# Moving the hidden-row transposes of tiles 5 to 7 and half of tile 7's x transpose from the tensor engine to the SP transpose queue, with new homes in qT

A Trainium2 kernel in raw Bass, reviewed for correctness before it was run.

## The reference

~~~python
import numpy as np
import jax
import jax.numpy as jnp
def _softmax(x, axis=-1):
    return jax.nn.softmax(x, axis=axis)
def _gelu(x):
    return jax.nn.gelu(x, approximate=True)
def _silu(x):
    return jax.nn.silu(x)
def _sigmoid(x):
    return jax.nn.sigmoid(x)
def _layernorm(x, axis=-1, eps=1e-05):
    m = jnp.mean(x, axis=axis, keepdims=True)
    v = jnp.var(x, axis=axis, keepdims=True)
    return (x - m) / jnp.sqrt(v + eps)
def _scatter_add(tgt, idx, src, axis=0):
    return tgt.at[idx].add(src)
def _segment_sum(src, seg, n):
    return jax.ops.segment_sum(src, seg, n)
kernel_name = 'mk_flamingo_gated_d1_seqx_r2_026acd'
def setup_inputs(seed: int=0):
    np.random.seed(seed)
    _w = jnp.asarray
    def _rec_inputs():
        import jax
        import jax.numpy as jnp
        _rk = jax.random.key(seed)
        x = -0.000125 + 0.9999 * jax.random.normal(jax.random.fold_in(_rk, 1), (2, 1024, 2048), jnp.float32)
        _lenS = 1024 - jax.random.randint(jax.random.fold_in(_rk, 7), (2,), 0, max(1, 1024 // 4) + 1, jnp.int32)
        _lenS2 = 2048 - jax.random.randint(jax.random.fold_in(_rk, 8), (2,), 0, max(1, 2048 // 4) + 1, jnp.int32)
        _ctx_4096P = jax.random.normal(jax.random.fold_in(_rk, 11), (2, 16, 2048), jnp.float32)
        _ctx_4096c = jax.random.dirichlet(jax.random.fold_in(_rk, 511), 0.3 * jnp.ones((16,), jnp.float32), (2, 2048))
        _ctx_4096t = jnp.einsum('bsk,bkd->bsd', _ctx_4096c, _ctx_4096P)
        _ctx_4096t = _ctx_4096t * jax.lax.rsqrt(jnp.mean(jnp.square(_ctx_4096t)) + 1e-12) * 0.953939
        ctx_4096 = -5.72187e-05 + 0.999849 * (_ctx_4096t + 0.3 * jax.random.normal(jax.random.fold_in(_rk, 611), (2, 2048, 2048), jnp.float32))
        _g = jax.random.normal(jax.random.fold_in(_rk, 9001), (2, 1), jnp.float32)
        _g = jnp.sign(_g) * jnp.maximum(jnp.abs(_g), 1.0) + (_g == 0) * 1.0
        g_xattn = _g[0]
        g_ffn = _g[1]
        return (x, ctx_4096, g_xattn, g_ffn)
    x, ctx_4096, g_xattn, g_ffn = _rec_inputs()
    def _L0_xattn_setup():
        import jax, jax.numpy as jnp
        import numpy as np
        QMIN = 0.0
        QMAX = 255.0
        def fake_quant(x, scale, zp):
            s = scale.reshape(())
            z = zp.reshape(())
            q = jnp.clip(jnp.round(x / s + z), QMIN, QMAX)
            return (q - z) * s
        key = jax.random.key(seed)
        k1, k2 = jax.random.split(key)
        B, M, K, N = (4, 1024, 2048, 2048)
        x1 = jax.random.normal(k1, (B, M, K), dtype=jnp.float32)
        x2 = jax.random.normal(k2, (B, K, N), dtype=jnp.float32)
        x1_scale = jnp.full((1,), 8.0 / 255.0, dtype=jnp.float32)
        x1_zp = jnp.full((1,), 128.0, dtype=jnp.float32)
        x2_scale = jnp.full((1,), 8.0 / 255.0, dtype=jnp.float32)
        x2_zp = jnp.full((1,), 128.0, dtype=jnp.float32)
        return {'x1': x1, 'x2': x2, 'x1_scale': x1_scale, 'x1_zp': x1_zp, 'x2_scale': x2_scale, 'x2_zp': x2_zp}
    _L0_xattn_all = _L0_xattn_setup()
    _L0_xattn_in = {k: v for k, v in _L0_xattn_all.items() if k in ('x1_scale', 'x1_zp', 'x2_scale', 'x2_zp')}
    del _L0_xattn_all
    def _L0_ffn_setup():
        import jax, jax.numpy as jnp
        import numpy as np
        OUT, IN, RANK = (2048, 2048, 512)
        B, T = (4, 2048)
        key = jax.random.key(seed)
        kx, ku, ks, kv = jax.random.split(key, 4)
        x = jax.random.normal(kx, (B, T, IN), dtype=jnp.float32)
        U = jax.random.normal(ku, (OUT, RANK), dtype=jnp.float32) / np.sqrt(OUT)
        S = jax.random.uniform(ks, (RANK,), dtype=jnp.float32, minval=0.1, maxval=10.0)
        S = jnp.sort(S)[::-1]
        V = jax.random.normal(kv, (IN, RANK), dtype=jnp.float32) / np.sqrt(IN)
        return {'x': x, 'U': U, 'S': S, 'V': V}
    _L0_ffn_all = _L0_ffn_setup()
    _L0_ffn_in = {k: v for k, v in _L0_ffn_all.items() if k in ('U', 'S', 'V')}
    del _L0_ffn_all
    return {'x': x, 'ctx_4096': ctx_4096, 'g_xattn': g_xattn, 'g_ffn': g_ffn, 'L0_xattn_x1_scale': _L0_xattn_in['x1_scale'], 'L0_xattn_x1_zp': _L0_xattn_in['x1_zp'], 'L0_xattn_x2_scale': _L0_xattn_in['x2_scale'], 'L0_xattn_x2_zp': _L0_xattn_in['x2_zp'], 'L0_ffn_U': _L0_ffn_in['U'], 'L0_ffn_S': _L0_ffn_in['S'], 'L0_ffn_V': _L0_ffn_in['V']}
def reference(x, ctx_4096, g_xattn, g_ffn, L0_xattn_x1_scale, L0_xattn_x1_zp, L0_xattn_x2_scale, L0_xattn_x2_zp, L0_ffn_U, L0_ffn_S, L0_ffn_V):
    import jax
    import jax.numpy as jnp
    def _L0_xattn_ref(x1, x2, x1_scale, x1_zp, x2_scale, x2_zp):
        import jax, jax.numpy as jnp
        import numpy as np
        QMIN = 0.0
        QMAX = 255.0
        def fake_quant(x, scale, zp):
            s = scale.reshape(())
            z = zp.reshape(())
            q = jnp.clip(jnp.round(x / s + z), QMIN, QMAX)
            return (q - z) * s
        q1 = fake_quant(x1, x1_scale, x1_zp)
        q2 = fake_quant(x2, x2_scale, x2_zp)
        return jnp.matmul(q1, q2)
    def _L0_ffn_ref(x, U, S, V):
        import jax, jax.numpy as jnp
        import numpy as np
        OUT, IN, RANK = (2048, 2048, 512)
        B, T = (4, 2048)
        weight = U * S[None, :] @ V.T
        return jnp.einsum('bti,oi->bto', x, weight)
    x = x + jnp.tanh(g_xattn[0]) * _L0_xattn_ref(_layernorm(x, axis=-1), ctx_4096, L0_xattn_x1_scale, L0_xattn_x1_zp, L0_xattn_x2_scale, L0_xattn_x2_zp)
    x = x + jnp.tanh(g_ffn[0]) * _L0_ffn_ref(_layernorm(x, axis=-1), L0_ffn_U, L0_ffn_S, L0_ffn_V)
    return x
_drawn_inputs = setup_inputs
def setup_inputs(seed=0):
    import zlib
    import numpy as np
    out = dict(_drawn_inputs(seed))
    spreads = {}
    factors = {}
    for name, (base, spread) in spreads.items():
        noise = np.random.default_rng([zlib.crc32(name.encode()), seed]).standard_normal(out[name].shape)
        drawn = base * np.exp(spread * noise) if base else spread * noise
        out[name] = jnp.asarray(drawn.astype(out[name].dtype))
    for name, factor in factors.items():
        out[name] = (out[name] * factor).astype(out[name].dtype)
    return out
~~~

## The kernel before

This version passed the check below.

Parts that the change does not touch are left out, as marked.

~~~python
import concourse.bass as bass
from concourse import mybir
from contextlib import ExitStack
def gated_block_program(nc, x, ctx_in, params, U_t, S, V, out):
    f32, bf16, f16 = mybir.dt.float32, mybir.dt.bfloat16, mybir.dt.float16
    i32, u8 = mybir.dt.int32, mybir.dt.uint8
    ALU, ACT, AX = mybir.AluOpType, mybir.ActivationFunctionType, mybir.AxisListType
    P = 128
    NB, SEQ, D = x.shape
    RANK = V.shape[1]
    KT = D // P
    RT = RANK // P
    W = 512
    HW = 1024
    NQ = D // W
    TB = SEQ // P
    NT = NB * TB
    CK = 2
    CQ = KT // CK
    CB = NQ * CQ
    R = 4
    G = 3
    NST = 10
    CG = 4
    GW = P // CG
    H_PE = (5, 6, 7)
    X_PE = TB - 1
    NU8 = 8
    EPS = 1e-5
    MAGIC = 1.5 * 2.0 ** 23
    XS = 2.0 ** 9
    WS = 2.0 ** 14
    HS = 2.0 ** -15
    x_rows = x.rearrange("b s d -> (b s) d")
    out_rows = out.rearrange("b s d -> (b s) d")
# ... lines 36 to 39 left out
    with es:
        def sb(name, shape, dt):
            return es.enter_context(nc.sbuf_tensor(name, shape, dt))
        def sem(name):
            return es.enter_context(nc.semaphore(name))
# ... lines 45 to 73 left out
        bank = [es.enter_context(nc.psum_tensor(f"bank{i}", [P, W], f32)) for i in range(8)]
        hs, hT = hbuf[:, 0, :, :], hbuf[:, 1, :, :]
        x_u8 = qn[:, HW:D].bitcast(u8)
        s_all = corr[:, 3 * W:3 * W + RANK]
        v_raw = u_hl[:, :, :, :, :].rearrange("p n r a w -> p (n r) (a w)").bitcast(f32)
        junk = hT.rearrange("p k w -> p (k w)").bitcast(bf16)
        flat2 = lambda a: a.rearrange("p a w -> p (a w)")
        v_room = v_hl[:, :, :, :].rearrange("p k a w -> p k (a w)").bitcast(f32)
        q2_room = q2[:, :, :, :].rearrange("p n k w -> p n (k w)").bitcast(f32)\
            .rearrange("p n (s a w) -> p n s a w", s=4, a=CK)
        stages = [v_room[:, CK * i:CK * i + CK, :] for i in range(8)] + [stage[:, i, :, :] for i in range(2)]
        xT_q = lambda g: xT[:, g, :, :, :].rearrange("p a k w -> p (a k) w").bitcast(bf16)
        q_in = {0: qT[:, 1, :, :], 1: xT_q(0), 2: xT_q(1)}
        qT_of = lambda t: q_in[t] if t < G else qT[:, (t + 1) % 2, :, :]
        hT_of = lambda u: hT if u < NT - 1 else qT[:, 1, 0:2 * RT, :].bitcast(f16)
        u_homes = [(qn[:, :].bitcast(f32), flat2(qT[:, 1, :, :]).bitcast(f32)),
                   (flat2(v_raw[:, 3 * NQ:3 * NQ + 2, :]), flat2(v_raw[:, 3 * NQ + 2:KT, :])),
                   (flat2(stage[:, 0, :, :]), flat2(stage[:, 1, :, :])),
                   (flat2(u8r[:, 0:4, :]).bitcast(f32), flat2(u8r[:, 4:8, :]).bitcast(f32))]
        u_half = lambda n, i: u_homes[n][i]
        u_raw = lambda n, r: u_homes[n][r // 2][:, r % 2 * W:(r % 2 + 1) * W]
        (C_R1, C_R2, C_C1, C_C2, C_NC1, C_NC2, _, C_F2, C_TG1, C_TG2, C_AF1, C_AF2, C_A, C_AFF,
         C_SMAX, C_SMIN, C_TV, C_EPS, C_WARM) = [const[:, i:i + 1] for i in range(19)]
        C_R, C_C, C_NC, C_F, C_TG, C_AF = [const[:, i:i + 2] for i in range(0, 12, 2)]
        P_S1, P_S2, P_Z1, P_Z2 = [par[:, i:i + 1] for i in range(4)]
        P_S, P_Z, P_G, s_col = par[:, 0:2], par[:, 2:4], par[:, 4:6], par[:, 6:6 + RT]
        par_in = sem("par_in")
        x_in = [[sem(f"x_in{i}_{n}") for n in range(NQ)] for i in range(R)]
        s_in = sem("s_in")
        stage_in = [sem(f"stage_in{i}") for i in range(NST)]
        room_in = [sem(f"room_in{i}") for i in range(4)]
        spare_in = {k: sem(f"spare_in_{k}") for k in ("xn", "qn", "corr0", "corr1")}
        v_in = [sem(f"v_in{i}") for i in range(CQ)]
        u_in = [sem(f"u_in{n}") for n in range(NQ)]
        qT_in = sem("qT_in")
        xT_in = [sem(f"xT_in{g}") for g in range(2)]
        hT_in = sem("hT_in")
        hT_written = sem("hT_written")
        hT_copied = sem("hT_copied")
        xT_written = sem("xT_written")
        xT_copied = sem("xT_copied")
        ident_free = sem("ident_free")
        y_stored = [[sem(f"y_stored{i}_{n}") for n in range(NQ)] for i in range(R)]
        setup_ready = sem("setup_ready")
        ident_ready = sem("ident_ready")
        tanh_ready = sem("tanh_ready")
        small = sem("small")
        ratio_ready = sem("ratio_ready")
# ... lines 122 to 168 left out
        MIXED = [(6, 0), (6, 1), (7, 0), (6, 2), (6, 3), (7, 1), (7, 2), (7, 3)]
        unit = lambda t, n: G * n + t if t < G else 6 * NQ + MIXED.index((t, n)) if t in (6, 7) else NQ * t + n
        part_count = lambda t, h=1: 2 * t + h + 1 if t < G else 2 * G + t - G + 1
        WHOLE = (27, 31)
        POOL_WHOLE = (1, 2, 3, 4, 5)
        on_dve = lambda c: c in WHOLE or CQ <= c < CB and c % 2 == 1
        act_u8 = lambda c: c + 1 - sum(i <= c for i in WHOLE + POOL_WHOLE)
        dve_count = lambda c: sum(on_dve(i) for i in range(c + 1))
        pool_count = lambda c: c + 1 - dve_count(c)
        unit_bank = lambda t, n: bank[4 * (n % 2) + t] if t < G else bank[(unit(t, n) - NQ * G) % 3]
        colsum_bank = lambda b, n: bank[4 * (n % 2) + 3] if b == 0 else bank[n]
        h_bank = lambda u: bank[3 + u % 2]
        x_dma = lambda u: u + 1 - (u > X_PE)
        x_bank = lambda g, half: bank[(2 * g + half) % 3]
        h_dma = lambda u: u + 1 - sum(v <= u for v in H_PE)
        ident_h = ident_b[:, :].bitcast(f16)
        y_bank = lambda i: bank[5 + i % 3]
        part_hi = lambda n: corr[:, n * W:n * W + W // 2].bitcast(f16)
        part_lo = lambda n: corr[:, n * W + W // 2:(n + 1) * W].bitcast(f16)
        chunk = lambda c: (c // CB, c % CB // CQ, c % CQ)
        q2_chunk = lambda c: flat2(q2[:, c % CB // CQ, CK * (c % CQ):CK * (c % CQ) + CK, :])
        KORD = [[12, 13, 14, 15, 8, 9, 10, 11], [0, 1, 2, 3, 4, 5, 6, 7]]
        VORD = [k // 2 for g in KORD for k in g[::2]]
        VP = KT // 2
        GROUPS = ((0, 1), (1, NQ + 1))
        xhalf = lambda t, g: ring[:, t % R, (1 - g) * HW:(2 - g) * HW]
        S1_END = lambda t: unit(t, NQ - 1) + 1
        stage0, stage1 = stages[8:10]
        room = [q2_room[:, 3, i, :, :] for i in range(4)]
# ... lines 198 to 201 left out
        PLACES = {"stage0": (stage0, stage_in[8]), "stage1": (stage1, stage_in[9]),
# ... lines 203 to 206 left out
        ORDER = ["stage0", "stage1"] * 5 + ["xn", "qn", "corr0", "corr1", "stage0", "stage1", "qn", "corr0", "corr1",
# ... lines 208 to 212 left out
        XN_CHUNK = CB + ORDER.index("xn")
        QN_CHUNK, CORR_CHUNK = used["qn"], max(used["corr0"], used["corr1"])
        LANDED = {c: 16 * sum(SPOT[i][1] is SPOT[c][1] for i in range(c + 1)) for c in range(2 * CB)}
        NEXT = {SPOT[c][2]: c for c in range(CB, 2 * CB) if SPOT[c][2] is not None}
        block = es.enter_context(nc.Block())
        @block.gpsimd
        def _(pool):
            def op2(c):
                b, n, i = chunk(c)
                if c in POOL_WHOLE:
                    pool.wait_ge(SPOT[c][1], LANDED[c])
                    nc.gpsimd.tensor_scalar(u8r[:, c % NU8, :], flat2(SPOT[c][0]), C_R2, P_Z2, ALU.mult, ALU.add)\
                        .then_inc(ctx_u8_pool, 1)
                    pool.wait_ge(ctx_u8_pool, POOL_WHOLE.index(c) + 1)
                else:
                    pool.wait_ge(ctx_u8, act_u8(c))
                if c == 0:
                    pool.wait_ge(centre_ready, 1)
                if b > 0:
                    pool.wait_ge(s1_done, unit(TB * b - 1, n) + 1)
                nc.gpsimd.tensor_scalar(q2_chunk(c), u8r[:, c % NU8, :], C_NC2, 1.0, ALU.add, ALU.mult)\
                    .then_inc(q2_pool, 1)
# ... lines 235 to 238 left out
            def pre(t, n):
                pool.wait_ge(x1_row, t + 1)
                pool.wait_ge(corr_ready, NQ * (t // TB) + n + 1)
                nc.gpsimd.tensor_tensor(xq(t, n), xq(t, n), corr[:, n * W:(n + 1) * W], ALU.add).then_inc(x1_pre, 1)
            nc.gpsimd.memset(ident_b[:, :], 0.0).then_inc(setup_ready, 1)
# ... lines 244 to 247 left out
            nc.gpsimd.affine_select(out=ident_b[:, :], in_=ident_b[:, :], compare_op=ALU.not_equal, fill=1.0,
                                    base=0, pattern=[[-1, P]], channel_multiplier=1).then_inc(ident_ready, 1)
            nc.gpsimd.memset(ones_h[:, :], 4.0 / GW).then_inc(setup_ready, 1)
            for c in range(CQ):
# ... lines 252 to 262 left out
            for t in range(G, NT):
# ... lines 264 to 266 left out
                if t == G:
                    pool.wait_ge(t_written, 2 * G)
                    nc.gpsimd.memset(ident_h, 0.0).then_inc(ident_free, 1)
                    pool.wait_ge(ident_free, 1)
                    nc.gpsimd.affine_select(out=ident_h, in_=ident_h, compare_op=ALU.not_equal, fill=1.0, base=0,
                                            pattern=[[-1, P]], channel_multiplier=1).then_inc(ident_ready, 1)
                if t not in (6, 7):
                    pre_row(t)
# ... lines 275 to 282 left out
        def _(sp):
# ... lines 284 to 287 left out
            def load_chunk(c):
                b, n, i = chunk(c)
                if c >= NST and c - NST in WHOLE:
                    sp.wait_ge(ctx_u8_dve, WHOLE.index(c - NST) + 1)
                elif c >= NST and c - NST in POOL_WHOLE:
                    sp.wait_ge(ctx_u8_pool, POOL_WHOLE.index(c - NST) + 1)
                elif c >= NST:
                    sp.wait_ge(ctx_u8, act_u8(c - NST))
                sp.dma_start(SPOT[c][0], ctx_k[b, :, CK * i:CK * i + CK, n * W:(n + 1) * W]).then_inc(SPOT[c][1], 16)
            def load_v(j):
                sp.dma_start(v_raw[:, 2 * j:2 * j + 2, :], V_k[:, 2 * j:2 * j + 2, :]).then_inc(v_in[j], 16)
            def q_transpose(t):
                sp.wait_ge(qn_ready, part_count(t))
                if t > G:
                    sp.wait_ge(s1_done, S1_END(t - 2 if t > G + 1 else 0))
                sp.dma_start_transpose(qT_of(t), qn[:, :]).then_inc(qT_in, 16)
            def x_transpose_half(u, g):
                sp.wait_ge(xs_hi, 2 * u + g + 1)
                sp.wait_ge(xs_lo, 2 * u + g + 1)
                if u >= 1:
                    sp.wait_ge(mm3_half, 2 * (u - 1) + g + 1)
                else:
                    sp.wait_ge(s1_done, S1_END(G - 1))
                sp.dma_start_transpose(xT[:, g, :, :, :].rearrange("p a k w -> p (a k) w"),
                                       flat2(xs[:, g, :, :])).then_inc(xT_in[g], 16)
            def x_transpose(u):
                x_transpose_half(u, 0)
                x_transpose_half(u, 1)
            def h_transpose(u):
                sp.wait_ge(h_hi, u + 1)
                sp.wait_ge(h_lo, u + 1)
                if u == 0:
                    sp.wait_ge(sq_done, 16)
                if u == NT - 1:
                    sp.wait_ge(s1_done, S1_END(NT - 2))
                elif u >= 1:
                    sp.wait_ge(y_done, NQ * u)
                sp.dma_start_transpose(hT_of(u), hs.rearrange("p k w -> p (k w)")).then_inc(hT_in, 16)
            def store(u, n):
                if NQ * u + n == NQ * NT - 1:
                    for h in range(2):
                        o = n * W + h * W // 2
                        sp.wait_ge(y_ready, NQ * NT + h)
                        sp.dma_start(out_rows[u * P:(u + 1) * P, o:o + W // 2], ring[:, u % R, o:o + W // 2])\
                            .then_inc(y_stored[u % R][n], 16)
                    return
# ... lines 334 to 353 left out
            def u_load(n):
                if n == 0:
                    sp.wait_ge(qT_in, 16)
                    sp.wait_ge(s1_done, S1_END(0))
                elif n == 1:
                    sp.wait_ge(split_lo, 2)
# ... lines 360 to 415 left out
            for n in range(NQ):
                store(3, n)
            q_transpose(6)
            for n in range(NQ):
                load_x(7, n)
            x_transpose_half(5, 0)
            x_transpose_half(5, 1)
            h_transpose(4)
            q_transpose(7)
            x_transpose(6)
            for n in range(NQ):
                store(4, n)
            for n in range(NQ):
                load_x(8, n)
            turn(5, False)
            q_transpose(8)
            turn(6, False)
            q_transpose(9)
            turn(7, False)
            q_transpose(10)
            x_transpose(8)
            x_transpose(9)
            h_transpose(8)
            for u in range(TB, NT - 2):
                if u + 3 < NT:
                    q_transpose(u + 3)
                x_transpose(u + 2)
                turn(u)
            h_transpose(NT - 1)
            turn(NT - 2, False)
            turn(NT - 1, False)
            for i in range(R):
                for n in range(NQ):
                    sp.wait_ge(y_stored[i][n], 16 * (NT // R + (i == R - 1 and n == NQ - 1)))
        @block.tensor
        def _(pe):
            def q_pieces(t, h):
# ... lines 453 to 456 left out
                for k in range(8):
                    mm = nc.tensor.transpose(dst[:, k * P:(k + 1) * P], qn[:, (8 * h + k) * P:(8 * h + k + 1) * P],
                                             ident_b[:, :])
                mm.then_inc(t_written, 1)
            def need_chunk(c):
                if on_dve(c):
# ... lines 463 to 465 left out
            def colsum(b, n, k0=0, k1=KT):
                if k0 == 0 and b == 0 and n >= 2:
                    pe.wait_ge(corr_ready, n - 1)
                if k0 == 0 and b > 0:
                    if n < NQ - 1:
                        pe.wait_ge(x1_ready, S1_END(TB - 1))
                    else:
                        pe.wait_ge(h_hi, TB - 1)
                        pe.wait_ge(h_lo, TB - 1)
                for k in range(k0, k1):
                    if k % CK == 0:
# ... lines 477 to 484 left out
                if k1 == KT:
                    mm.then_inc(colsum_done, 1)
            def colsum_total(n):
                pe.wait_ge(setup_ready, 5)
# ... lines 489 to 493 left out
            def s1_part(t, n, k0=0, k1=KT):
                i = unit(t, n)
                if k0 == 0:
                    if t < G:
                        if n == 0:
                            pe.wait_ge(t_read, 2 * t + 1)
                        if n >= 2:
                            pe.wait_ge(x1_ready, unit(t, n - 2) + 1)
                    else:
                        if n == 0:
                            pe.wait_ge(qT_in, 16 * (t - G + 1))
                        if i < NQ * G + 3:
                            pe.wait_ge(x1_ready, unit(i - NQ * G, 2) + 1)
                        else:
                            pe.wait_ge(x1_ready, i - 2)
                        if t == TB and n == 0:
                            pe.wait_ge(corr_ready, 2 * NQ - 1)
# ... lines 511 to 515 left out
                if k1 == KT:
                    mm.then_inc(s1_done, 1)
            def s1(t):
                for n in range(NQ):
                    s1_part(t, n)
            def mm3(u):
                if u == 0:
                    pe.wait_ge(corr_ready, NQ - 1)
                elif u == 1:
                    pe.wait_ge(x1_ready, unit(0, NQ - 1) + 1)
                    pe.wait_ge(norm_ready, 1)
                else:
                    pe.wait_ge(h_hi, u - 1)
                    pe.wait_ge(h_lo, u - 1)
                if u - 2 in H_PE:
                    pe.wait_ge(hT_copied, H_PE.index(u - 2) + 1)
                if u == TB:
                    pe.wait_ge(corr_ready, 2 * NQ)
                for g in range(2):
                    if u == X_PE:
                        pe.wait_ge(xT_copied, 2 * g + 2)
                    else:
                        pe.wait_ge(xT_in[g], 16 * x_dma(u))
                    for a, k in enumerate(KORD[g]):
                        if u == 0 and a % 2 == 0:
                            pe.wait_ge(split_hi, VORD.index(k // 2) + 1)
                        for half in range(2):
                            nc.tensor.matmul(h_bank(u)[:, :], xT[:, g, half, k % 8, :], v_hl[:, k, 0, :],
                                             start=(g == 0 and a == 0 and half == 0), stop=False)
                    for a, k in enumerate(KORD[g]):
                        if u == 0 and a % 2 == 0:
                            pe.wait_ge(split_lo, VORD.index(k // 2) + 1)
                        mm = nc.tensor.matmul(h_bank(u)[:, :], xT[:, g, 0, k % 8, :], v_hl[:, k, 1, :],
                                              start=False, stop=(g == 1 and a == 7))
                    mm.then_inc(mm3_half, 1)
            def x_pieces(g):
                pe.wait_ge(xs_hi, 2 * X_PE + g + 1)
                pe.wait_ge(xs_lo, 2 * X_PE + g + 1)
                for half in range(2):
                    if 2 * g + half < 3:
                        pe.wait_ge(x1_ready, S1_END(TB - 1) - (2, 1, 0)[2 * g + half])
                    else:
                        pe.wait_ge(xT_copied, 1)
                    dst = x_bank(g, half)[:, :].bitcast(f16)
                    for k in range(8):
                        mm = nc.tensor.transpose(dst[:, k * P:(k + 1) * P], xs[:, g, half, k * P:(k + 1) * P], ident_h)
                    mm.then_inc(xT_written, 1)
            def h_pieces(u):
                if u == H_PE[0]:
                    pe.wait_ge(ident_ready, 2)
                pe.wait_ge(h_hi, u + 1)
                pe.wait_ge(h_lo, u + 1)
                dst = h_bank(u)[:, :].bitcast(f16)
                for k in range(2 * RT):
                    mm = nc.tensor.transpose(dst[:, k * P:(k + 1) * P], hs[:, k, :], ident_h)
                mm.then_inc(hT_written, 1)
            def mm4(u):
                if u in H_PE:
                    pe.wait_ge(hT_copied, H_PE.index(u) + 1)
                else:
                    pe.wait_ge(hT_in, 16 * h_dma(u))
                for n in range(NQ):
                    i = NQ * u + n
                    if i < 2:
                        pe.wait_ge(x1_ready, unit(1 + i, NQ - 1) + 1)
                    elif i == 2:
                        pe.wait_ge(corr_ready, NQ)
                        pe.wait_ge(norm_ready, 2)
                    else:
                        pe.wait_ge(y_ready, i - 2)
                    if u == 0:
                        pe.wait_ge(split_hi, VP + RT * (n + 1))
                    if u == TB - 1 and n == 2:
                        for j in range(NQ - 1):
                            colsum_total(j)
                    t_hi, t_lo = hT_of(u)[:, 0:RT, :], hT_of(u)[:, RT:2 * RT, :]
                    if i == NQ * NT - 1:
                        for h in range(2):
# ... lines 594 to 600 left out
                            for r in range(RT):
                                mm = nc.tensor.matmul(dst, t_hi[:, r, :], w[:, r, 1, :], start=False, stop=(r == RT - 1))
                            mm.then_inc(y_done, 1)
                        continue
                    for r in range(RT):
                        nc.tensor.matmul(y_bank(i)[:, :], t_hi[:, r, :], u_hl[:, n, r, 0, :], start=(r == 0), stop=False)
                        nc.tensor.matmul(y_bank(i)[:, :], t_lo[:, r, :], u_hl[:, n, r, 0, :], start=False, stop=False)
                    for r in range(RT):
                        if u == 0:
                            pe.wait_ge(split_lo, VP + RT * n + r + 1)
                        mm = nc.tensor.matmul(y_bank(i)[:, :], t_hi[:, r, :], u_hl[:, n, r, 1, :],
                                              start=False, stop=(r == RT - 1))
                    mm.then_inc(y_done, 1)
            def norm_sums(g):
                c0, c1 = 8 * g, 8 * g + 8
# ... lines 616 to 619 left out
                else:
                    pe.wait_ge(corr_ready, NQ)
                    dst = bank[7][:, c0:c1]
                nc.tensor.matmul(dst, ones_f[:, :], ssq[:, c0:c1], start=True, stop=True).then_inc(norm_sum, 1)
            pe.wait_ge(setup_ready, 4)
            pe.wait_ge(ident_ready, 1)
            colsum(0, 0, 0, CK)
            q_pieces(0, 0)
# ... lines 628 to 664 left out
            mm4(2)
            s1(5)
            mm4(3)
            mm3(4)
            for i, (t, n) in enumerate(MIXED):
                if i == 2:
                    mm3(5)
                s1_part(t, n)
            mm4(4)
            h_pieces(5)
            x_pieces(0)
            mm3(6)
            x_pieces(1)
            mm4(5)
            h_pieces(6)
            mm3(7)
            mm4(6)
            h_pieces(7)
            for n in range(NQ - 1):
                colsum(1, n)
            mm4(7)
            colsum(1, NQ - 1)
            s1_part(8, 0)
            colsum_total(NQ - 1)
            for n in range(1, NQ):
                s1_part(8, n)
            s1(9)
            mm3(8)
            s1(10)
            for u in range(TB, NT - 1):
                mm3(u + 1)
                mm4(u)
# ... lines 697 to 700 left out
        def _(act):
# ... lines 702 to 710 left out
            def refill(c):
# ... lines 712 to 714 left out
                act.dma_start(SPOT[c][0], ctx_k[b, :, CK * i:CK * i + CK, n * W:(n + 1) * W]).then_inc(SPOT[c][1], 16)
            def stream(a, b):
                for i in range(a, b):
                    op1(CB + i)
# ... lines 719 to 734 left out
            def qT_half(t, h):
                act.wait_ge(t_written, 2 * t + h + 1)
                nc.scalar.activation(qT_of(t)[:, 8 * h:8 * h + 8, :].rearrange("p k w -> p (k w)"),
                                     bank[4 + 2 * (t % 2) + h][:, :].bitcast(bf16), ACT.Copy).then_inc(t_read, 1)
            def root1(t):
                act.wait_ge(var1_ready, t + 1)
                nc.scalar.activation(ln1[:, t % 2, 3:4], ln1[:, t % 2, 1:2], ACT.Sqrt, bias=C_EPS).then_inc(root1_ready, 1)
            def root2(u):
                act.wait_ge(var2_ready, u + 1)
                nc.scalar.activation(ln2[:, u % 2, 3:4], ln2[:, u % 2, 1:2], ACT.Sqrt, bias=C_EPS).then_inc(root2_ready, 1)
            def weight_root(g):
                w0, w1 = GROUPS[g]
                act.wait_ge(norm_total, g + 1)
                nc.scalar.activation(wsc[:, 1, w0:w1], wsc[:, 0, w0:w1], ACT.Sqrt).then_inc(norm_root, 1)
            def x_hi_half(u, g):
                scale, bias = ln2[:, u % 2, 8:9], ln2[:, u % 2, 9:10]
                act.wait_ge(ln2_ready, u + 1)
                if u - 1 == X_PE:
                    act.wait_ge(xT_written, 2 * g + 2)
                elif u > 0:
                    act.wait_ge(xT_in[g], 16 * x_dma(u - 1))
                nc.scalar.activation(xs[:, g, 0, :], xhalf(u, g), ACT.Identity, bias=bias, scale=scale).then_inc(xs_hi, 1)
            def x_hi(u):
                x_hi_half(u, 0)
                x_hi_half(u, 1)
            def hid_hi(u):
                act.wait_ge(mm3_half, 2 * u + 2)
                if u - 1 in H_PE:
                    act.wait_ge(hT_written, H_PE.index(u - 1) + 1)
                elif u > 0:
                    act.wait_ge(hT_in, 16 * h_dma(u - 1))
                else:
                    act.wait_ge(s1_done, S1_END(G - 1))
                nc.scalar.activation(hs[:, 0:RT, :].rearrange("p k w -> p (k w)"), h_bank(u)[:, :], ACT.Copy, scale=HS)\
                    .then_inc(h_hi, 1)
            def hT_copy(u):
                act.wait_ge(hT_written, H_PE.index(u) + 1)
                act.wait_ge(y_done, NQ * u)
                nc.scalar.activation(hT[:, :, :].rearrange("p k w -> p (k w)"), h_bank(u)[:, :].bitcast(f16), ACT.Copy)\
                    .then_inc(hT_copied, 1)
            def column_parts(n):
                act.wait_ge(colsum_done, NQ + n + 1)
                act.wait_ge(x1_pre, unit(TB - 1, n) + 1)
                if n == 0:
                    act.wait_ge(ctx_u8, act_u8(CORR_CHUNK))
                nc.scalar.activation(part_hi(n), colsum_bank(1, n)[:, :], ACT.Copy, scale=0.25).then_inc(parts_hi, 1)
            def column_correction(b, n):
                if b > 0:
                    act.wait_ge(colsum_summed, n + 1)
# ... lines 784 to 813 left out
            def u_high(n):
                act.wait_ge(norm_ready, 2)
                act.wait_ge(split_lo, VP + RT * (0, 0, 0, 2)[n])
                for r in range(RT):
                    nc.scalar.activation(u_hl[:, n, r, 0, :], u_raw(n, r), ACT.Copy, scale=us_scale[:, n, r:r + 1])\
# ... lines 819 to 892 left out
            op2(4)
            act.wait_ge(split_lo, VP + RT * NQ)
            refill(CB)
            refill(CB + 1)
# ... lines 897 to 915 left out
            act.wait_ge(qT_in, 16 * (7 - G + 1))
            refill(CB + ORDER.index("qn"))
            hid_hi(5)
            stream(8, 10)
            act.wait_ge(x1_pre, S1_END(TB - 1))
            refill(CB + ORDER.index("corr0"))
            refill(CB + ORDER.index("corr1"))
            stream(10, 12)
            root2(6)
            x_hi(6)
            stream(12, 14)
            act.wait_ge(s1_done, S1_END(TB - 1))
            for i in range(4):
                refill(CB + ORDER.index(f"room{i}"))
            root2(7)
            x_hi_half(7, 0)
            stream(14, 17)
            hT_copy(5)
            x_hi_half(7, 1)
            stream(17, 22)
            hid_hi(6)
            stream(22, 26)
            hT_copy(6)
            root1(8)
            stream(26, 30)
            op2(8)
            hid_hi(7)
            stream(30, 32)
            hT_copy(7)
            root1(9)
            for n in range(NQ - 1):
                column_parts(n)
            for n in range(NQ - 1):
                column_correction(1, n)
            op2(9)
            column_parts(3)
            column_correction(1, 3)
            root1(10)
            op2(10)
            root2(8)
            x_hi(8)
            root2(9)
# ... lines 958 to 968 left out
        def _(dve):
# ... lines 970 to 978 left out
            def ratios():
                dve.wait_ge(par_in, 16)
                nc.vector.reciprocal(C_R, P_S).then_inc(ratio_ready, 1)
                dve.wait_ge(ratio_ready, 1)
                step(ts(C_C, P_Z, 0.0, 255.0, ALU.max, ALU.min))
# ... lines 984 to 1005 left out
            def variance1(t):
                mean, var, neg, _, half_var = [ln1[:, t % 2, i:i + 1] for i in range(5)]
                dve.wait_ge(st_done, t + 1)
                nc.vector.bn_aggr(ln1[:, t % 2, 0:2], st1[:, :, :]).then_inc(var1_ready, 1)
                dve.wait_ge(var1_ready, t + 1)
                early(ts(neg, mean, -1.0, None, ALU.mult))
                early(ts(half_var, var, EPS, -0.5, ALU.add, ALU.mult))
            def quantise(t):
# ... lines 1014 to 1024 left out
                if t == R:
                    dve.wait_ge(split_lo, VP + RT)
                if t == TB:
                    dve.wait_ge(ctx_u8, act_u8(QN_CHUNK))
# ... lines 1029 to 1043 left out
            def op2(c):
                if c in WHOLE:
# ... lines 1046 to 1048 left out
                    ts(u8r[:, c % NU8, :], flat2(SPOT[c][0]), C_R2, P_Z2, ALU.mult, ALU.add).then_inc(ctx_u8_dve, 1)
                    dve.wait_ge(ctx_u8_dve, WHOLE.index(c) + 1)
                else:
                    dve.wait_ge(ctx_u8, act_u8(c))
                ts(q2_chunk(c), u8r[:, c % NU8, :], C_NC2, None, ALU.add).then_inc(q2_dve, 1)
            def x1_unit(t, n):
                i = unit(t, n)
                dve.wait_ge(x1_pre, i + 1)
                dve.wait_ge(s1_done, i + 1)
                stt(xq(t, n), unit_bank(t, n)[:, :], C_A, xq(t, n), ALU.mult, ALU.add).then_inc(x1_ready, 1)
                dve.wait_ge(x1_ready, i + 1)
                nc.vector.bn_stats(st2[:, t % R, n, :], xq(t, n)).then_inc(st2_ready, 1)
            def x1_units(t, ns):
                for n in ns:
                    x1_unit(t, n)
            def variance2(u):
                mean, var, neg, _, half_var = [ln2[:, u % 2, i:i + 1] for i in range(5)]
                dve.wait_ge(st2_ready, S1_END(u))
                if u >= 2:
                    dve.wait_ge(xs_hi, 2 * (u - 1))
                nc.vector.bn_aggr(ln2[:, u % 2, 0:2], st2[:, u % R, :, :]).then_inc(var2_ready, 1)
                dve.wait_ge(var2_ready, u + 1)
                early(ts(neg, mean, -1.0, None, ALU.mult))
# ... lines 1072 to 1083 left out
            def x_lo_half(u, g):
                mean, scale = ln2[:, u % 2, 0:1], ln2[:, u % 2, 8:9]
                if 2 * u + g > 0:
                    dve.wait_ge(xs_lo, 2 * u + g)
                if u == 6 and g == 0:
                    dve.wait_ge(ctx_u8, act_u8(XN_CHUNK))
                ts(xn[:, :], xhalf(u, g), mean, scale, ALU.subtract, ALU.mult).then_inc(xn_ready, 1)
                dve.wait_ge(xn_ready, 2 * u + g + 1)
                dve.wait_ge(xs_hi, 2 * u + g + 1)
                tt(xs[:, g, 1, :], xn[:, :], xs[:, g, 0, :], ALU.subtract).then_inc(xs_lo, 1)
            def x_lo(u):
                x_lo_half(u, 0)
                x_lo_half(u, 1)
            def xT_copy(g):
                for half in range(2):
                    dve.wait_ge(xT_written, 2 * g + half + 1)
                    dve.wait_ge(mm3_half, 2 * (X_PE - 1) + g + 1)
                    nc.vector.tensor_copy(xT[:, g, half, :, :].rearrange("p k w -> p (k w)"),
                                          x_bank(g, half)[:, :].bitcast(f16)).then_inc(xT_copied, 1)
            def hid_lo(u):
                dve.wait_ge(h_hi, u + 1)
                flat = lambda a: a.rearrange("p k w -> p (k w)")
                stt(flat(hs[:, RT:2 * RT, :]), h_bank(u)[:, :], HS, flat(hs[:, 0:RT, :]), ALU.mult, ALU.subtract)\
                    .then_inc(h_lo, 1)
            def column_low(n):
                dve.wait_ge(parts_hi, n + 1)
                stt(part_lo(n), colsum_bank(1, n)[:, :], 0.25, part_hi(n), ALU.mult, ALU.subtract).then_inc(parts_lo, 1)
            def y_unit(u, n):
                i = NQ * u + n
                if i == NQ * NT - 1:
                    for h in range(2):
                        o = h * W // 2
                        dve.wait_ge(y_done, i + 1 + h)
                        stt(xq(u, n)[:, o:o + W // 2], y_bank(i + h)[:, o:o + W // 2], cy[:, n:n + 1],
                            xq(u, n)[:, o:o + W // 2], ALU.mult, ALU.add).then_inc(y_ready, 1)
                    return
                dve.wait_ge(y_done, i + 1)
                stt(xq(u, n), y_bank(i)[:, :], cy[:, n:n + 1], xq(u, n), ALU.mult, ALU.add).then_inc(y_ready, 1)
            def y_units(u):
                for n in range(NQ):
                    y_unit(u, n)
            def norm_sum_up(g):
# ... lines 1126 to 1129 left out
                else:
                    sums = bank[7][:, 8:16].rearrange("p (n a) -> p n a", a=2)
                nc.vector.tensor_reduce(wsc[:, 0, w0:w1], sums, AX.X, ALU.add).then_inc(norm_total, 1)
            def norm(g):
                w0, w1 = GROUPS[g]
# ... lines 1135 to 1154 left out
            def u_low(n):
                for r in range(RT):
                    dve.wait_ge(split_hi, VP + RT * n + r + 1)
                    stt(u_hl[:, n, r, 1, :], u_raw(n, r), us_scale[:, n, r:r + 1], u_hl[:, n, r, 0, :],
                        ALU.mult, ALU.subtract).then_inc(split_lo, 1)
# ... lines 1160 to 1274 left out
            x_lo_half(6, 1)
            x1_units(7, (2, 3))
            stats2(7)
            y_unit(4, 0)
            x_lo_half(7, 0)
            y_unit(4, 1)
            y_unit(4, 2)
            y_unit(4, 3)
            x_lo_half(7, 1)
            xT_copy(0)
            hid_lo(6)
            xT_copy(1)
            y_unit(5, 0)
            y_unit(5, 1)
            sums1(8)
            variance1(8)
            y_unit(5, 2)
            y_unit(5, 3)
            quantise(8)
            hid_lo(7)
            row_correction(8)
# ... lines 1296 to 1344 left out
_SCALARS = ['L0_xattn_x1_scale', 'L0_xattn_x2_scale', 'L0_xattn_x1_zp', 'L0_xattn_x2_zp', 'g_xattn', 'g_ffn']
_OUTS = [((2, 1024, 2048), 'float32')]
def kernel(**inputs):
# ... lines 1348 to 1353 left out
    S = _np.asarray(inputs['L0_ffn_S'])
# ... lines 1355 to 1357 left out
    for name, a in (('x', inputs['x']), ('ctx_4096', inputs['ctx_4096']), ('params', params),
# ... lines 1359 to 1361 left out
        args.append(nc.dram_tensor(f"in_{name}_dram", a.shape, _mybir.dt.from_np(a.dtype), kind="ExternalInput").ap())
    for i, (shape, dtype) in enumerate(_OUTS):
        dt = _mybir.dt.from_np(_np.dtype(dtype))
        args.append(nc.dram_tensor(f"out_{i}_dram", shape, dt, kind="ExternalOutput").ap())
# ... lines 1366 to 1369 left out
~~~

## The change

Tiles 5, 6 and 7 used to have their hidden rows transposed by the tensor engine into PSUM and copied back by ScalarE. The new version sends them through the DMA transpose that every other tile uses. To keep the single `hT` buffer from serialising them, tiles 5 and 7 land in the halves of `qT` that stage one has just finished reading. Tile 7's x transpose now takes its first half by DMA and keeps only the second half on the tensor engine. This frees PE, ScalarE and VectorE time around the change of batch.

~~~diff
--- before.py
+++ after.py
@@ -22,9 +22,8 @@
     G = 3
     NST = 10
     CG = 4
     GW = P // CG
-    H_PE = (5, 6, 7)
     X_PE = TB - 1
     NU8 = 8
     EPS = 1e-5
     MAGIC = 1.5 * 2.0 ** 23
@@ -84,9 +83,11 @@
         stages = [v_room[:, CK * i:CK * i + CK, :] for i in range(8)] + [stage[:, i, :, :] for i in range(2)]
         xT_q = lambda g: xT[:, g, :, :, :].rearrange("p a k w -> p (a k) w").bitcast(bf16)
         q_in = {0: qT[:, 1, :, :], 1: xT_q(0), 2: xT_q(1)}
         qT_of = lambda t: q_in[t] if t < G else qT[:, (t + 1) % 2, :, :]
-        hT_of = lambda u: hT if u < NT - 1 else qT[:, 1, 0:2 * RT, :].bitcast(f16)
+        h_home = {5: qT[:, 1, 0:2 * RT, :].bitcast(f16), 7: qT[:, 0, 0:2 * RT, :].bitcast(f16),
+                  NT - 1: qT[:, 1, 0:2 * RT, :].bitcast(f16)}
+        hT_of = lambda u: h_home.get(u, hT)
         u_homes = [(qn[:, :].bitcast(f32), flat2(qT[:, 1, :, :]).bitcast(f32)),
                    (flat2(v_raw[:, 3 * NQ:3 * NQ + 2, :]), flat2(v_raw[:, 3 * NQ + 2:KT, :])),
                    (flat2(stage[:, 0, :, :]), flat2(stage[:, 1, :, :])),
                    (flat2(u8r[:, 0:4, :]).bitcast(f32), flat2(u8r[:, 4:8, :]).bitcast(f32))]
@@ -107,10 +108,8 @@
         u_in = [sem(f"u_in{n}") for n in range(NQ)]
         qT_in = sem("qT_in")
         xT_in = [sem(f"xT_in{g}") for g in range(2)]
         hT_in = sem("hT_in")
-        hT_written = sem("hT_written")
-        hT_copied = sem("hT_copied")
         xT_written = sem("xT_written")
         xT_copied = sem("xT_copied")
         ident_free = sem("ident_free")
         y_stored = [[sem(f"y_stored{i}_{n}") for n in range(NQ)] for i in range(R)]
@@ -177,11 +176,10 @@
         pool_count = lambda c: c + 1 - dve_count(c)
         unit_bank = lambda t, n: bank[4 * (n % 2) + t] if t < G else bank[(unit(t, n) - NQ * G) % 3]
         colsum_bank = lambda b, n: bank[4 * (n % 2) + 3] if b == 0 else bank[n]
         h_bank = lambda u: bank[3 + u % 2]
-        x_dma = lambda u: u + 1 - (u > X_PE)
-        x_bank = lambda g, half: bank[(2 * g + half) % 3]
-        h_dma = lambda u: u + 1 - sum(v <= u for v in H_PE)
+        x_dma = lambda u, g: u + 1 - (g == 1 and u > X_PE)
+        x_bank = lambda half: bank[half]
         ident_h = ident_b[:, :].bitcast(f16)
         y_bank = lambda i: bank[5 + i % 3]
         part_hi = lambda n: corr[:, n * W:n * W + W // 2].bitcast(f16)
         part_lo = lambda n: corr[:, n * W + W // 2:(n + 1) * W].bitcast(f16)
@@ -299,8 +297,10 @@
             def q_transpose(t):
                 sp.wait_ge(qn_ready, part_count(t))
                 if t > G:
                     sp.wait_ge(s1_done, S1_END(t - 2 if t > G + 1 else 0))
+                if t in (TB, TB + 1):
+                    sp.wait_ge(y_done, NQ * (6 if t == TB else 8))
                 sp.dma_start_transpose(qT_of(t), qn[:, :]).then_inc(qT_in, 16)
             def x_transpose_half(u, g):
                 sp.wait_ge(xs_hi, 2 * u + g + 1)
                 sp.wait_ge(xs_lo, 2 * u + g + 1)
@@ -317,12 +317,12 @@
                 sp.wait_ge(h_hi, u + 1)
                 sp.wait_ge(h_lo, u + 1)
                 if u == 0:
                     sp.wait_ge(sq_done, 16)
-                if u == NT - 1:
-                    sp.wait_ge(s1_done, S1_END(NT - 2))
+                if u in h_home:
+                    sp.wait_ge(s1_done, S1_END({5: 6, 7: 7, NT - 1: NT - 2}[u]))
                 elif u >= 1:
-                    sp.wait_ge(y_done, NQ * u)
+                    sp.wait_ge(y_done, NQ * {6: 5, 8: 7}.get(u, u))
                 sp.dma_start_transpose(hT_of(u), hs.rearrange("p k w -> p (k w)")).then_inc(hT_in, 16)
             def store(u, n):
                 if NQ * u + n == NQ * NT - 1:
                     for h in range(2):
@@ -421,15 +421,19 @@
             x_transpose_half(5, 0)
             x_transpose_half(5, 1)
             h_transpose(4)
             q_transpose(7)
+            h_transpose(5)
             x_transpose(6)
             for n in range(NQ):
                 store(4, n)
             for n in range(NQ):
                 load_x(8, n)
+            x_transpose_half(7, 0)
+            h_transpose(6)
             turn(5, False)
             q_transpose(8)
+            h_transpose(7)
             turn(6, False)
             q_transpose(9)
             turn(7, False)
             q_transpose(10)
@@ -526,17 +530,15 @@
                     pe.wait_ge(norm_ready, 1)
                 else:
                     pe.wait_ge(h_hi, u - 1)
                     pe.wait_ge(h_lo, u - 1)
-                if u - 2 in H_PE:
-                    pe.wait_ge(hT_copied, H_PE.index(u - 2) + 1)
                 if u == TB:
                     pe.wait_ge(corr_ready, 2 * NQ)
                 for g in range(2):
-                    if u == X_PE:
-                        pe.wait_ge(xT_copied, 2 * g + 2)
+                    if u == X_PE and g == 1:
+                        pe.wait_ge(xT_copied, 2)
                     else:
-                        pe.wait_ge(xT_in[g], 16 * x_dma(u))
+                        pe.wait_ge(xT_in[g], 16 * x_dma(u, g))
                     for a, k in enumerate(KORD[g]):
                         if u == 0 and a % 2 == 0:
                             pe.wait_ge(split_hi, VORD.index(k // 2) + 1)
                         for half in range(2):
@@ -547,34 +549,21 @@
                             pe.wait_ge(split_lo, VORD.index(k // 2) + 1)
                         mm = nc.tensor.matmul(h_bank(u)[:, :], xT[:, g, 0, k % 8, :], v_hl[:, k, 1, :],
                                               start=False, stop=(g == 1 and a == 7))
                     mm.then_inc(mm3_half, 1)
-            def x_pieces(g):
+            def x_pieces():
+                g = 1
+                pe.wait_ge(ident_ready, 2)
                 pe.wait_ge(xs_hi, 2 * X_PE + g + 1)
                 pe.wait_ge(xs_lo, 2 * X_PE + g + 1)
                 for half in range(2):
-                    if 2 * g + half < 3:
-                        pe.wait_ge(x1_ready, S1_END(TB - 1) - (2, 1, 0)[2 * g + half])
-                    else:
-                        pe.wait_ge(xT_copied, 1)
-                    dst = x_bank(g, half)[:, :].bitcast(f16)
+                    pe.wait_ge(x1_ready, S1_END(TB - 1))
+                    dst = x_bank(half)[:, :].bitcast(f16)
                     for k in range(8):
                         mm = nc.tensor.transpose(dst[:, k * P:(k + 1) * P], xs[:, g, half, k * P:(k + 1) * P], ident_h)
                     mm.then_inc(xT_written, 1)
-            def h_pieces(u):
-                if u == H_PE[0]:
-                    pe.wait_ge(ident_ready, 2)
-                pe.wait_ge(h_hi, u + 1)
-                pe.wait_ge(h_lo, u + 1)
-                dst = h_bank(u)[:, :].bitcast(f16)
-                for k in range(2 * RT):
-                    mm = nc.tensor.transpose(dst[:, k * P:(k + 1) * P], hs[:, k, :], ident_h)
-                mm.then_inc(hT_written, 1)
             def mm4(u):
-                if u in H_PE:
-                    pe.wait_ge(hT_copied, H_PE.index(u) + 1)
-                else:
-                    pe.wait_ge(hT_in, 16 * h_dma(u))
+                pe.wait_ge(hT_in, 16 * (u + 1))
                 for n in range(NQ):
                     i = NQ * u + n
                     if i < 2:
                         pe.wait_ge(x1_ready, unit(1 + i, NQ - 1) + 1)
@@ -670,17 +659,13 @@
                 if i == 2:
                     mm3(5)
                 s1_part(t, n)
             mm4(4)
-            h_pieces(5)
-            x_pieces(0)
             mm3(6)
-            x_pieces(1)
+            x_pieces()
             mm4(5)
-            h_pieces(6)
             mm3(7)
             mm4(6)
-            h_pieces(7)
             for n in range(NQ - 1):
                 colsum(1, n)
             mm4(7)
             colsum(1, NQ - 1)
@@ -748,31 +733,24 @@
                 nc.scalar.activation(wsc[:, 1, w0:w1], wsc[:, 0, w0:w1], ACT.Sqrt).then_inc(norm_root, 1)
             def x_hi_half(u, g):
                 scale, bias = ln2[:, u % 2, 8:9], ln2[:, u % 2, 9:10]
                 act.wait_ge(ln2_ready, u + 1)
-                if u - 1 == X_PE:
-                    act.wait_ge(xT_written, 2 * g + 2)
+                if u - 1 == X_PE and g == 1:
+                    act.wait_ge(xT_written, 2)
                 elif u > 0:
-                    act.wait_ge(xT_in[g], 16 * x_dma(u - 1))
+                    act.wait_ge(xT_in[g], 16 * x_dma(u - 1, g))
                 nc.scalar.activation(xs[:, g, 0, :], xhalf(u, g), ACT.Identity, bias=bias, scale=scale).then_inc(xs_hi, 1)
             def x_hi(u):
                 x_hi_half(u, 0)
                 x_hi_half(u, 1)
             def hid_hi(u):
                 act.wait_ge(mm3_half, 2 * u + 2)
-                if u - 1 in H_PE:
-                    act.wait_ge(hT_written, H_PE.index(u - 1) + 1)
-                elif u > 0:
-                    act.wait_ge(hT_in, 16 * h_dma(u - 1))
+                if u > 0:
+                    act.wait_ge(hT_in, 16 * u)
                 else:
                     act.wait_ge(s1_done, S1_END(G - 1))
                 nc.scalar.activation(hs[:, 0:RT, :].rearrange("p k w -> p (k w)"), h_bank(u)[:, :], ACT.Copy, scale=HS)\
                     .then_inc(h_hi, 1)
-            def hT_copy(u):
-                act.wait_ge(hT_written, H_PE.index(u) + 1)
-                act.wait_ge(y_done, NQ * u)
-                nc.scalar.activation(hT[:, :, :].rearrange("p k w -> p (k w)"), h_bank(u)[:, :].bitcast(f16), ACT.Copy)\
-                    .then_inc(hT_copied, 1)
             def column_parts(n):
                 act.wait_ge(colsum_done, NQ + n + 1)
                 act.wait_ge(x1_pre, unit(TB - 1, n) + 1)
                 if n == 0:
@@ -923,26 +901,23 @@
             stream(10, 12)
             root2(6)
             x_hi(6)
             stream(12, 14)
+            root2(7)
+            x_hi_half(7, 0)
+            stream(14, 17)
             act.wait_ge(s1_done, S1_END(TB - 1))
             for i in range(4):
                 refill(CB + ORDER.index(f"room{i}"))
-            root2(7)
-            x_hi_half(7, 0)
-            stream(14, 17)
-            hT_copy(5)
             x_hi_half(7, 1)
             stream(17, 22)
             hid_hi(6)
             stream(22, 26)
-            hT_copy(6)
             root1(8)
             stream(26, 30)
             op2(8)
             hid_hi(7)
             stream(30, 32)
-            hT_copy(7)
             root1(9)
             for n in range(NQ - 1):
                 column_parts(n)
             for n in range(NQ - 1):
@@ -1093,14 +1068,14 @@
                 tt(xs[:, g, 1, :], xn[:, :], xs[:, g, 0, :], ALU.subtract).then_inc(xs_lo, 1)
             def x_lo(u):
                 x_lo_half(u, 0)
                 x_lo_half(u, 1)
-            def xT_copy(g):
+            def xT_copy():
                 for half in range(2):
-                    dve.wait_ge(xT_written, 2 * g + half + 1)
-                    dve.wait_ge(mm3_half, 2 * (X_PE - 1) + g + 1)
-                    nc.vector.tensor_copy(xT[:, g, half, :, :].rearrange("p k w -> p (k w)"),
-                                          x_bank(g, half)[:, :].bitcast(f16)).then_inc(xT_copied, 1)
+                    dve.wait_ge(xT_written, half + 1)
+                    dve.wait_ge(mm3_half, 2 * X_PE)
+                    nc.vector.tensor_copy(xT[:, 1, half, :, :].rearrange("p k w -> p (k w)"),
+                                          x_bank(half)[:, :].bitcast(f16)).then_inc(xT_copied, 1)
             def hid_lo(u):
                 dve.wait_ge(h_hi, u + 1)
                 flat = lambda a: a.rearrange("p k w -> p (k w)")
                 stt(flat(hs[:, RT:2 * RT, :]), h_bank(u)[:, :], HS, flat(hs[:, 0:RT, :]), ALU.mult, ALU.subtract)\
@@ -1280,11 +1255,10 @@
             y_unit(4, 1)
             y_unit(4, 2)
             y_unit(4, 3)
             x_lo_half(7, 1)
-            xT_copy(0)
             hid_lo(6)
-            xT_copy(1)
+            xT_copy()
             y_unit(5, 0)
             y_unit(5, 1)
             sums1(8)
             variance1(8)
~~~

## The check

The check is the build for the chip, then a run in the instruction-level simulator with its race detector on. The run must end, and the outputs must be finite and agree with the reference within bounds. The ways it can end:

A. it passes
B. a data race: two accesses to the same memory (SBUF, PSUM or DRAM) that nothing orders, a PSUM bank conflict among them
C. a semaphore race: a wait that different increments can meet, or an increment or clear that is not ordered with a wait and can change what the wait sees
D. deadlock or hang: instructions wait on each other for ever, whether the build finds the cycle, the simulator stops, or the run times out
E. NaN or inf turns up in an output or on the way
F. wrong values: finite, but they differ from the reference by more than the check allows
G. a read of memory that was never written or still holds another tile's data, or an access out of bounds
H. the build refuses the kernel: no space, an operand or instruction that the hardware rules do not allow, or a check of the builder such as low-precision accumulation
I. the chip stops the program with an error

## The review, before the run

**Homes in `qT` (riskiest).** `qT_of(t)` is `qT[:, (t + 1) % 2]`, so q6 and q8 use half 1, and q7 and q9 use half 0.
- h5 lands in half 1 after `S1_END(6)` = unit(6,3)+1 = 29. `MIXED` puts (6,3) at 28, so all reads of q6 are finished.
- q8 overwrites that half after `y_done` ≥ 24, the end of mm4(5).
- h7 lands in half 0 after `S1_END(7)` = 32. q9 waits for `y_done` ≥ 32, the end of mm4(7).
- q10 needs only s1(8), because h5 ended before q8 was written.

**`hT`.** h6 waits for `y_done` ≥ 20, so mm4(4), the last reader, is done. h8 waits for 28, the end of mm4(6). h9 onward is unchanged.

**`hs` and `hT_in`.** All sixteen tiles now increment `hT_in` by 16. `hid_hi(u)` waits for 16·u and `mm4(u)` for 16·(u+1). `h_transpose(u)` needs `h_hi` ≥ u+1, so only one transpose is in flight per count. `hid_lo` follows `h_hi`.

**x of tile 7.**
- `xT_in[0]` now counts every tile and `xT_in[1]` skips tile 7. `x_dma(7,0)` = 8, `x_dma(8,0)` = 9 and `x_dma(8,1)` = 8, all correct.
- The DMA half waits for `mm3_half` ≥ 13. The copied half waits for 14, so mm3(6) has left both.
- `x_hi_half(8,1)` waits for `xT_written` ≥ 2, and `x_transpose_half(8,1)` for `mm3_half` ≥ 16.

**PSUM.**
- `x_pieces` writes banks 0 and 1 after `x1_ready` ≥ 32, so no stage-one result is still unread there.
- VectorE copies them out. `colsum(1,0)` and `colsum(1,1)` reuse the banks only after mm3(7), which waits for `xT_copied` ≥ 2 on the same PE stream.
- Bank 4 goes from hid(5) to mm3(7) through `h_hi`/`h_lo` ≥ 6. Bank 3 still has its 5 and 7 waits.
- The `ident_ready` ≥ 2 wait moved into `x_pieces`, now the only user of `ident_h`.

**Deadlock, SP order.**
- `h_transpose(5)` now stands ahead of `x_transpose(6)`. It needs `hid_hi(5)`, which ScalarE runs before `x_hi(6)`. It needs `hid_lo(5)`, which must precede `x_lo_half(6, 1)` since it does not appear after it. It also needs s1(6,3), which PE runs before mm3(6). (7,0) precedes (6,3) in `MIXED`, and q7 is issued earlier on SP. None of these needs x6.
- `x_transpose_half(7,0)` needs x_hi and x_lo of 7 and mm3(6). All of those need at most x6, so mm3(7) is served.
- `h_transpose(7)` follows q8. ScalarE runs `op2(8)` before `hid_hi(7)`, and VectorE runs `quantise(8)` before `hid_lo(7)`.

**Least trusted: q9's new wait on mm4(7).** mm4(7) needs `y_ready` ≥ 29, which is y_unit(7,0), and part of VectorE's order is not shown. If quantise(10), which needs q9 read out of `qn`, came first, there would be a cycle. It cannot. quantise(10) depends on `root1(10)`, which ScalarE runs after `column_parts(3)`. That waits for colsum(1,3), which PE runs after mm4(7). The old version already forced y_unit(7,0) first. Row 10's load belongs with `turn(6, False)`, ahead of q9.

**ScalarE reorder.** The room refills move behind `stream(14, 17)`. `ORDER` positions 14 to 16 are stage0, stage1 and qn, and no room appears before 19. The refills still precede `stream(17, 22)` and still follow `s1_done` ≥ 32.

**VectorE reorder.** `hid_lo(6)` before `xT_copy()` needs `hid_hi(6)`, hence mm3(6) and h5. Neither needs the copy.

**Transposes and numerics.** All DMA transposes stay on SP, so no two descriptor streams transpose at once, the silent corruption described in the Trainium skill's "DMA: Bandwidth & Descriptors". Data stay fp16 with the same shapes as the other tiles, so the numbers do not change.

What remains is a stale name in an unshown line, or a limit on semaphore values now that `hT_in` reaches 256. Nothing shown points to either.

Chances: A 90, B 3, C 1, D 3, E 0.5, F 1, G 0.5, H 1, I 0.

Forecast: A

## The result

The version passed the check. It also gave the right result on a Trainium2 chip.

## Why

**`qT` as a home for h5 and h7.** `qT_of(t)` is `qT[:, (t + 1) % 2, :, :]`, so q6 and q8 use half 1, and q7 and q9 use half 0.
- In `MIXED`, (6,3) is unit 28 and (7,3) is unit 31. `S1_END({5: 6, 7: 7, NT - 1: NT - 2}[u])` is therefore 29 for h5 and 32 for h7. Every stage-one read of the half is done before the hidden rows land on it.
- On the way out, `sp.wait_ge(y_done, NQ * (6 if t == TB else 8))` gives 24 for q8 and 32 for q9, the ends of mm4(5) and mm4(7).
- Those matmuls waited for `hT_in`, so the home has been both written and read by then.
- For q9, the older wait on `s1_done` ≥ 32 is the same one h7 has. Without the new line, no printed line would order q9's write against mm4(7)'s reads (not run). For q8 the new wait may partly repeat what the left-out body of `turn(5, False)` gives.

**`hT` for the other tiles.** `NQ * {6: 5, 8: 7}.get(u, u)` is 20 for h6 and 28 for h8. The last readers of `hT` are then mm4(4) and mm4(6), because 5 and 7 live elsewhere. Both waits repeat an order that `h_hi` ≥ u+1 already gives: `hid_hi(u)` waits for mm3(u), PE runs mm3(6) after mm4(4) and mm3(8) after mm4(6), and matmuls complete in program order.

**Counts.** Every hidden tile now adds 16 to `hT_in`, so `16 * u` in `hid_hi` and `16 * (u + 1)` in `mm4` count whole transposes. They cannot be met by a mixture: `h_transpose(u)` needs `h_hi` ≥ u+1, and `hid_hi(u)` needs all earlier transposes landed. `x_dma(u, g)` drops one only for g = 1 after tile 7, giving `x_dma(8,0)` = 9 and `x_dma(8,1)` = 8. Keeping the old one-argument rule for both halves would have let tile 8's g = 0 waits pass on tile 7's transpose (not run).

**PSUM.** `h_pieces` used to write `h_bank(u)` and ScalarE's `hT_copy` read it, which is why mm3 waited for `hT_copied`. With both gone, `h_hi` and `h_lo` ≥ u−1 cover the hidden-row readers of the bank in mm3(7) to mm3(9). Bank 3 also holds colsum(1, 3) in between, and for that mm3(8) keeps its wait on `corr_ready` ≥ 8. `x_pieces` writes banks 0 and 1 after `x1_ready` ≥ 32. VectorE copies them after `xT_written`, and PE reaches `colsum(1, 0)` only after mm3(7) has waited for `xT_copied` ≥ 2.

**Progress.** On SP, `h_transpose(5)` stands after `q_transpose(7)` and before `x_transpose(6)`. Its inputs are `hid_hi(5)`, `hid_lo(5)` and s1(6,3). ScalarE places `hid_hi(5)` before `x_hi(6)`, and PE places s1(6,3) before mm3(6). Likewise `h_transpose(7)` stands before q9, so mm4(7), which q9 waits for, can get its rows. Had `h_transpose(7)` stood after q9, SP would wait for mm4(7) while mm4(7) waited for h7 (not run).

**What stays open.** No run leaves one of these waits out, so none is shown to be necessary. The bodies of `turn`, and VectorE's order after `row_correction(8)`, are not printed; that they fit is known from the pass. No time was given, so nothing shows whether the change is faster.

## On a chip

Nothing printed says that the simulator checks for crossbar transposes overlapping on two descriptor streams, which the Trainium skill's "DMA: Bandwidth & Descriptors" says can corrupt silently on silicon. In the printed code every DMA transpose goes through `sp.dma_start_transpose` and ScalarE's refills are plain copies, and the chip run gave the right result. That run shows correct output under its own timing only; the ordering itself rests on the waits in the code.

## The review in hindsight

The forecast was right. The deciding step was counting both ends of each borrowed half: "h7 lands in half 0 after `S1_END(7)` = 32. q9 waits for `y_done` ≥ 32, the end of mm4(7)."

The second was the cycle test on q9, which went through `root1(10)`, `column_parts(3)` and colsum(1,3) to show that quantise(10) already had to follow mm4(7).

Two steps were weaker than they sounded. "Row 10's load belongs with `turn(6, False)`" was a guess about a body that is not printed. The place of `hid_lo(5)` was inferred from its absence in the printed stretch. The pass bears both out only in the sense that nothing hung.

The closing worry that `hT_in` reaches 256 came to nothing: the last tile's `mm4` waits for exactly that value, and the run ended.

## What to carry to other kernels

When a buffer gets a second tenant, write down for each half the last reader before the new tenant and the next writer after it, and put a number on both waits. When a tile moves from one mechanism to another, recount every semaphore that counted the old set, separately for each half if only one half moves. When a wait is deleted, name the reads and writes that it ordered and check for each that it is gone or ordered by another wait. A new wait on an in-order issue queue also needs a check that nothing the awaited work needs is queued behind it.
